# A change to a kernel

A Trainium2 kernel in raw Bass. Each change is traced through the code before it is run; then its result is given, and at the end why.

## The inputs

The reference program's inputs, by name, type and shape:

~~~text
x: float32 [16, 128, 512]
ctx_2048: float32 [16, 128, 512]
L0_attn_Wq: float32 [512, 512]
L0_attn_Wk: float32 [512, 128]
L0_attn_Wv: float32 [512, 128]
L0_attn_Wo: float32 [512, 512]
L0_attn_b_out: float32 [512]
L0_xattn_Wq: float32 [128, 128]
L0_xattn_bq: float32 [128]
L0_xattn_Wk: float32 [128, 128]
L0_xattn_bk: float32 [128]
L0_xattn_Wv: float32 [128, 128]
L0_xattn_bv: float32 [128]
L0_xattn_Wo: float32 [128, 128]
L0_xattn_bo: float32 [128]
L0_ffn_ln1_w: float32 [512]
L0_ffn_ln2_w: float32 [512]
L0_ffn_Wq: float32 [512, 512]
L0_ffn_Wk: float32 [512, 512]
L0_ffn_Wv: float32 [512, 512]
L0_ffn_Wo: float32 [512, 512]
L0_ffn_A: float32 [512, 16]
L0_ffn_B: float32 [16, 2048]
L0_ffn_W_in_base: float32 [2048, 512]
L0_ffn_W_up_base: float32 [2048, 512]
L0_ffn_W_down: float32 [512, 2048]
L1_attn_Wq: float32 [512, 512]
L1_attn_Wk: float32 [512, 512]
L1_attn_Wv: float32 [512, 512]
L1_attn_Wo: float32 [512, 512]
L1_attn_gamma: float32 [32]
L1_attn_beta: float32 [32]
L1_ffn_router_w: float32 [64, 512]
L1_ffn_router_bias: float32 [64]
L1_ffn_gate_w: float32 [64, 128, 512]
L1_ffn_up_w: float32 [64, 128, 512]
L1_ffn_down_w: float32 [64, 512, 128]
L1_ffn_sh_gate_w: float32 [2, 512, 512]
L1_ffn_sh_up_w: float32 [2, 512, 512]
L1_ffn_sh_down_w: float32 [2, 512, 512]
~~~

## The kernel

This version passes the check below. Parts that the changes do not touch are left out, as marked.

~~~python
import concourse.bass as bass
from concourse import mybir
from contextlib import ExitStack
F32 = mybir.dt.float32
BF16 = mybir.dt.bfloat16
F32R = mybir.dt.float32r
U32 = mybir.dt.uint32
ACT = mybir.ActivationFunctionType
ALU = mybir.AluOpType
AX = mybir.AxisListType
P = 128
B = 16
D = 512
# ... lines 14 to 26 left out
    def sb(self, name, shape, dt=F32):
        return self.ctx.enter_context(self.nc.sbuf_tensor(name, shape, dt))
# ... lines 29 to 39 left out
def cross_attention(nc, tag, H, x_in, q_stack, k_stack, v_rows, x_out, half_d, dt, wo_d=None, bo_d=None):
    C = P // H
    L = 512
# ... lines 43 to 45 left out
    RING = 8
# ... lines 47 to 50 left out
    MP = 3 if dt == BF16 else 2
# ... lines 52 to 66 left out
    m_dram = nc.dram_tensor(f"{tag}_m_dram", (UNITS, P, MP, 64), plain).ap()
    o_dram = nc.dram_tensor(f"{tag}_o_dram", (B, NG // SHARE, P, L), F32).ap()
    recip_dram = nc.dram_tensor(f"{tag}_recip_dram", (B, P, QW), F32).ap()
    with Phase(nc) as ph:
        sem, sb = ph.sem, ph.sb
# ... lines 72 to 75 left out
        probs = sb(f"{tag}_probs", [P, 8, L])
# ... lines 77 to 83 left out
        m_rest = sb(f"{tag}_m_rest", [P, 64])
        m_parts = sb(f"{tag}_m_parts", [P, 2, MP, 64], dt)
# ... lines 86 to 111 left out
        m_ld = [sem(f"{tag}_m_ld{i}") for i in range(2)]
# ... lines 113 to 134 left out
        with block:
            @block.sync
            def _(sp):
# ... lines 138 to 157 left out
                def send_max(it, j):
# ... lines 159 to 163 left out
                    for half in range(2):
                        for m in range(MP):
                            src = m_dram[bass.ds(u, 1), :, m, 32 * half:32 * half + 32].rearrange(
                                "o (a r) c -> (o r) a c", a=4)
                            row = 64 * half + ROWS + m
                            dst = q_st[row:row + 1, j % RING, :, :].bitcast(plain).rearrange("p h t -> p (h t)")
# ... lines 170 to 222 left out
            def _(pe):
# ... lines 224 to 253 left out
                def values(it, j, st, part):
                    u = it * RING + j
                    queries = slice(part * L // 2, (part + 1) * L // 2)
                    if part == 0:
                        if st == 0:
                            pe.wait_ge(v_placed, it * NBS + j // NG + 1)
                            if j % SHARE == 0 and begun(u):
                                pe.wait_ge(o_copied, shared(u))
                        pe.wait_ge(exp_done, u * EXPS + st * 4 + 4)
                    for i in range(2):
                        for half in range(2):
                            h = half * 2 + i
                            mm = nc.tensor.matmul(o_ps[32 * h:32 * h + 32, queries],
                                                  v_aug[:, (j // NG) % NBS, st, head_of(j, h), :],
                                                  probs[:, (st * 4 + i * 2 + half) % 8, queries],
                                                  start=(j % SHARE == 0 and st == 0 and part == 0),
                                                  stop=(last_shared(j) and st == KT - 1),
                                                  skip_group_check=True)
                    if part == 1:
                        mm.then_inc(av_done, 1)
                def project(b, bank, exps):
                    pe.wait_ge(const_ld, 16 * NCONST)
                    pe.wait_ge(o_normed, b + 1)
                    pe.wait_ge(exp_done, exps)
# ... lines 278 to 308 left out
            def _(act):
                def exps(it, j, e):
                    u = it * RING + j
                    step = u * KT + e // 4
                    act.wait_ge(st_full, u * EXPS + e + 1)
                    if e % 4 == 0 and begun(step - 1):
                        act.wait_ge(av_done, step - 1)
                    nc.scalar.activation(probs[:, e % 8, :], st_ps[:, st_bank(j, e), :], ACT.Exp).then_inc(exp_done, 1)
# ... lines 317 to 337 left out
            def _(dve):
# ... lines 339 to 352 left out
                def turn_max(it, j):
                    u = (it + j // RING) * RING + j % RING
                    dve.wait_ge(max_done, 2 * KT * (u + 1))
                    if begun(u - 1):
                        dve.wait_ge(m_step, (u - 1) * STEPS)
                    nc.vector.transpose(m_t[:, j % 2, :], maxes[:, j % 2, :]).then_inc(m_turned, 1)
                def reciprocals(b):
# ... lines 360 to 362 left out
                    nc.vector.reciprocal(recip_small[:, :], sums[:, :]).then_inc(recip_done, 1)
# ... lines 364 to 383 left out
                def finish_norm(b, i):
# ... lines 385 to 387 left out
                    nc.vector.tensor_scalar(x_new[:, i % 2, :], y[:, :], mv[:, 0:1], rstd[:, 0:1],
                                            ALU.subtract, ALU.mult).then_inc(x_done, 1)
# ... lines 390 to 423 left out
            def _(pool):
# ... lines 425 to 451 left out
                def gather_o(it, jb):
# ... lines 453 to 455 left out
                    if begun(b):
                        pool.wait_ge(recip_done, b)
# ... lines 458 to 460 left out
                    if begun(b):
                        pool.wait_ge(o_normed, b)
# ... lines 463 to 465 left out
                def spread_recip(b):
                    pool.wait_ge(recip_done, b + 1)
# ... lines 468 to 471 left out
                    src = recip_dram[bass.ds(b, 1), :, :].rearrange("o (h k) w -> (o h) (k w)", h=H)
                    src = bass.AP(src.tensor, src.offset, [list(src.ap[0]), [0, C]] + [list(a) for a in src.ap[1:]])
                    pool.sem_inc(passed_pool, 1)
                    pool.dma_start(recip[:, :], src).then_inc(recip_moved, 16)
                def normalize(b, i, rnd):
# ... lines 477 to 483 left out
                    nc.gpsimd.tensor_tensor(o_norm[:, :], o_all[:, :], recip[:, :], ALU.mult).then_inc(o_normed, 1)
                    if not PROJ:
                        pool.wait_ge(o_normed, b + 1)
# ... lines 487 to 490 left out
                def split_max(it, j):
# ... lines 492 to 494 left out
                    if begun(u - 1):
                        pool.wait_ge(m_ld[j % 2], 32 * MP * (it * (RING // 2) + j // 2))
                    pool.sem_inc(passed_pool, 1)
                    nc.gpsimd.tensor_copy(out[:, 0, :], whole).then_inc(m_step, 1)
                    pool.wait_ge(m_step, u * STEPS + 1)
                    pool.sem_inc(passed_pool, 1)
                    rest = m_rest[:, :] if MP == 3 else out[:, 1, :]
                    nc.gpsimd.tensor_tensor(rest, whole, out[:, 0, :], ALU.subtract).then_inc(m_step, 1)
                    if MP == 3:
                        pool.wait_ge(m_step, u * STEPS + 2)
                        pool.sem_inc(passed_pool, 1)
                        nc.gpsimd.tensor_copy(out[:, 1, :], rest).then_inc(m_step, 1)
                        pool.wait_ge(m_step, u * STEPS + 3)
                        pool.sem_inc(passed_pool, 1)
                        nc.gpsimd.tensor_tensor(out[:, 2, :], rest, out[:, 1, :], ALU.subtract).then_inc(m_step, 1)
                    pool.wait_ge(m_step, (u + 1) * STEPS)
# ... lines 511 to 558 left out
                store_x(B - 2, 0)
                normalize(B - 1, B - 1, B // 2 - 1)
                power(B - 1)
# ... lines 562 to 567 stand in the diff
def batches(eng, body):
    body(0, 0)
    body(1, 1)
    with eng.Fori(1, B // 2 - 1) as it:
        body(it * 2, 0)
        body(it * 2 + 1, 1)
    body(B - 2, 0)
    body(B - 1, 1)
# ... lines 576 to 582 stand in the diff
    AHEAD = 5
    BLOCKS = 2 * DK
    with Phase(nc) as ph:
        sem, sb = ph.sem, ph.sb
# ... lines 587 to 589 left out
        a_w = sb(f"{tag}_a", [P, DK, R])
        ln_w = sb(f"{tag}_ln_w", [P, 2, DK])
        ident = sb(f"{tag}_ident", [P, P])
# ... lines 593 to 602 stand in the diff
        mean_eps = sb(f"{tag}_mean_eps", [P, 1])
        rstd = sb(f"{tag}_rstd", [P, 1])
        x_rms = sb(f"{tag}_x_rms", [P, 2, D])
        x1 = sb(f"{tag}_x1", [P, 2, DK, P])
        x1_hi = sb(f"{tag}_x1_hi", [P, 2, DK, N], F32R)
        x1_lo = sb(f"{tag}_x1_lo", [P, 2, DK, N], F32R)
        h_t = sb(f"{tag}_h_t", [P, 2, DK, P])
        q_t = sb(f"{tag}_q_t", [P, 2, DK, N])
# ... lines 611 to 620 stand in the diff
        mod = sb(f"{tag}_mod", [R, 2, P])
        proj_ps = ph.ps(f"{tag}_proj", [P, 2, D])
        sc_ps = ph.ps(f"{tag}_sc", [P, NJ, D])
# ... lines 624 to 626 left out
        mask_ld = sem(f"{tag}_mask_ld")
        w_ld = [sem(f"{tag}_w_ld{i}") for i in range(4)]
        x_ld = [sem(f"{tag}_x_ld{i}") for i in range(2)]
        h_stored = [sem(f"{tag}_h_stored{i}") for i in range(2)]
# ... lines 631 to 640 stand in the diff
            return m[:, :].rearrange("p (o s) -> p o s", o=1).to_broadcast([P, DK, P])
        def tokens(n):
            return slice(n % 4 * P, (n % 4 + 1) * P)
# ... lines 644 to 647 left out
        with nc.Block() as block:
            @block.sync
            def _(sp):
                def load(n):
                    if n >= 2:
                        sp.wait_ge(rms_done, n - 1)
                    sp.dma_start(x[:, n % 2, :], x_in[n, :, :]).then_inc(x_ld[n % 2], 16)
                def store_h(n):
# ... lines 656 to 664 stand in the diff
                def load_weights(which, src):
                    if which >= 2:
                        sp.wait_ge(w_lo_done, which - 1)
                    sp.dma_start(w_raw[:, which % 2, :, :], src).then_inc(w_ld[which], 16)
                load(0)
                for dst, src in ((minus_half, half_d), (ident, ident_d)):
                    sp.dma_start(dst[:, :], src).then_inc(const_ld, 16)
# ... lines 672 to 678 stand in the diff
                for n in range(2, 10):
                    load(n)
# ... lines 681 to 701 left out
            def _(pe):
# ... lines 703 to 744 left out
                def project_v(n):
# ... lines 746 to 753 left out
                    for t, (a, w) in enumerate(((x1_hi, w_hi), (x1_hi, w_lo), (x1_lo, w_hi))):
                        for dk in range(DK):
                            mm = nc.tensor.matmul(proj_ps[:, 0, :], a[:, n // 4 % 2, dk, tokens(n)], w[:, 2, dk, :],
                                                  start=(t == 0 and dk == 0), stop=(t == 2 and dk == DK - 1))
                    mm.then_inc(v_full, 1)
                def scores(b):
                    if b % 4 == 0:
                        pe.wait_ge(qk_done, BLOCKS * (b // 4 + 1))
                    if b == 0:
                        pe.wait_ge(mask_ld, 16 * NMASK)
                    for j in range(NJ):
                        if b > 0:
                            pe.wait_ge(exp_done, 4 * (b - 1) + j + 1)
                        nc.tensor.matmul(sc_ps[:, j, :].rearrange("p (i s) -> p i s", i=DK), ident_bf[:, :],
                                         bcast(mask), start=True, stop=False, skip_group_check=True)
                    for f in range(DK):
                        for j in range(NJ):
                            r = slice(HD * j, HD * j + HD)
                            mm = nc.tensor.matmul(sc_ps[:, j, f * P:(f + 1) * P], q_t[r, b // 4 % 2, f, tokens(b)],
                                                  k_t[r, b // 4 % 2, f, tokens(b)], start=False, stop=(f == DK - 1),
                                                  skip_group_check=True)
                            if f == DK - 1:
                                mm.then_inc(s1_full, 1)
                def transpose_max(b):
# ... lines 778 to 801 stand in the diff
                        for j in range(NJ):
                            mm = nc.tensor.matmul(o_ps[HD * j:HD * j + HD, f * P:(f + 1) * P],
                                                  v[:, b % 2, (f * NJ + j) * HD:(f * NJ + j + 1) * HD],
                                                  probs[:, b % 2, j, f, :], start=True, stop=True, skip_group_check=True)
                    mm.then_inc(o_full, 1)
                    if b > 0:
                        pe.wait_ge(mod_done, b)
                    for j in range(NJ):
                        mm = nc.tensor.matmul(misc_ps[HD * j:HD * j + HD, :].rearrange("p (f t) -> p f t", f=DK),
                                              ones[:, :], probs[:, b % 2, j, :, :], start=True, stop=True,
                                              skip_group_check=True)
                    mm.then_inc(sums_full, 1)
                def modulate(b):
                    pe.wait_ge(o_normed, b + 1)
# ... lines 816 to 818 left out
                    mm.then_inc(mod_full, 1)
# ... lines 820 to 829 left out
                for f in range(DK):
                    for dk in range(DK):
                        mm = nc.tensor.matmul(misc_ps[:, f * R:(f + 1) * R], w_raw[:, 1, dk, f * P:(f + 1) * P],
                                              a_w[:, dk, :], start=(dk == 0), stop=(dk == DK - 1),
                                              skip_group_check=True)
# ... lines 835 to 838 left out
                pe.wait_ge(ones_done, 2)
                for b in range(B):
                    c = b + AHEAD
                    scores_t(b)
# ... lines 843 to 851 stand in the diff
                        project_v(b + 1)
                    if c + 4 < B:
# ... lines 854 to 856 left out
            def _(act):
# ... lines 858 to 876 left out
                def take_qk(k):
                    g, which, f = k // BLOCKS, k % BLOCKS // DK, k % DK
                    act.wait_ge(qk_full, k + 1)
                    if g >= 2 and k % BLOCKS == 0:
                        act.wait_ge(st_full, 16 * (g - 1))
                    nc.scalar.activation((q_t, k_t)[which][:, g % 2, f, :], proj_ps[:, k % 2, :], ACT.Copy,
                                         scale=(SCALE, 1.0)[which]).then_inc(qk_done, 1)
                def take_v(n):
                    act.wait_ge(v_full, n + 1)
                    if n >= 2:
                        act.wait_ge(o_full, n - 1)
                    nc.scalar.activation(v[:, n % 2, :], proj_ps[:, 0, :], ACT.Copy).then_inc(v_done, 1)
                def exps(b, j):
                    act.wait_ge(st_full, b * NJ + j + 1)
                    if b >= 2:
                        act.wait_ge(sums_full, b - 1)
                    nc.scalar.activation(probs[:, b % 2, j, :, :].rearrange("p f t -> p (f t)"), sc_ps[:, j, :],
                                         ACT.Exp).then_inc(exp_done, 1)
                def tanh(b):
                    act.wait_ge(mod_full, b + 1)
                    if b >= 2:
                        act.wait_ge(mod_stored[b % 2], b // 2 * 16)
                    nc.scalar.activation(mod[:, b % 2, :], misc_ps[0:R, 0:P], ACT.Tanh).then_inc(mod_done, 1)
# ... lines 900 to 936 left out
                        x1_high(c + 4)
                tanh(B - 1)
# ... lines 939 to 945 stand in the diff
                    if n > 0:
                        dve.wait_ge(rstd_done, n)
                    nc.vector.tensor_scalar(mean_eps[:, :], sumsq[:, :], 1.0 / D, RMS_EPS, ALU.mult, ALU.add
                                            ).then_inc(mean_done, 1)
                def weights_lo(which):
                    dve.wait_ge(w_hi_done, which + 1)
                    nc.vector.tensor_tensor(w_lo[:, which, :, :], w_raw[:, which % 2, :, :], w_hi[:, which, :, :],
                                            ALU.subtract).then_inc(w_lo_done, 1)
                def take_x(n):
                    dve.wait_ge(tr_full, n + 1)
                    src = proj_ps[:, 1, :].rearrange("p (f t) -> p f t", f=DK)
                    if n >= 2:
                        dve.wait_ge(x1_hi_done, n - 1)
                    nc.vector.tensor_tensor(x1[:, n % 2, :, :], src,
                                            ln_w[:, 0, :].rearrange("p (f o) -> p f o", o=1).to_broadcast([P, DK, P]),
                                            ALU.mult).then_inc(x1_done, 1)
                    if n >= 2:
                        dve.wait_ge(h_stored[n % 2], n // 2 * 16)
                    nc.vector.tensor_tensor(h_t[:, n % 2, :, :], src,
                                            ln_w[:, 1, :].rearrange("p (f o) -> p f o", o=1).to_broadcast([P, DK, P]),
                                            ALU.mult).then_inc(h_done, 1)
                def x1_low(n):
                    dve.wait_ge(x1_hi_done, n + 1)
                    wait_x1_free(dve, n)
                    nc.vector.tensor_tensor(x1_lo[:, n // 4 % 2, :, tokens(n)], x1[:, n % 2, :, :],
                                            x1_hi[:, n // 4 % 2, :, tokens(n)], ALU.subtract).then_inc(x1_lo_done, 1)
                def row_max(b):
                    if b >= 2:
                        dve.wait_ge(mT_full, b - 1)
                    for j in range(NJ):
                        dve.wait_ge(s1_full, b * NJ + j + 1)
                        nc.vector.tensor_reduce(maxes[:, b % 2, j * DK:(j + 1) * DK],
                                                sc_ps[:, j, :].rearrange("p (i s) -> p i s", i=DK), AX.X, ALU.max
                                                ).then_inc(max_done, 1)
# ... lines 980 to 996 stand in the diff
                        dve.wait_ge(o_normed, b)
                    nc.vector.reciprocal(recip[:, :], misc_ps[:, :]).then_inc(recip_done, 1)
                    dve.wait_ge(recip_done, b + 1)
                    if b > 0:
                        dve.wait_ge(mod_full, b)
                    nc.vector.tensor_tensor(o_norm[:, :], o_ps[:, :], recip[:, :], ALU.mult).then_inc(o_normed, 1)
# ... lines 1003 to 1018 left out
                for c in range(AHEAD):
                    mean(c + 5)
                    take_x(c + 4)
                    x1_low(c + 4)
                row_max(0)
# ... lines 1024 to 1029 stand in the diff
                    normalize(b)
                    if c + 5 < B:
                        mean(c + 5)
                    if c + 4 < B:
                        take_x(c + 4)
                        x1_low(c + 4)
            @block.gpsimd
# ... lines 1037 to 1044 left out
def grouped_attention(nc, tag, x_in, x_t_in, x_out, wq_d, wk_d, wv_d, wo_d, bo_d, perm_d, cos_d, sin_d, parity_d,
                      ident_d, half_d, ident_bf_d, mask_d, mask_t_d, ctx_in, next_w, next_bias_d, next_v_bias_d, next_cos_d,
                      next_sin_d, q_stack, k_stack, v_rows):
    KV, C, I = 8, 16, 4
    N = 4 * P
# ... lines 1050 to 1053 left out
    with Phase(nc) as ph:
        sem, sb = ph.sem, ph.sb
# ... lines 1056 to 1065 left out
        ident = sb(f"{tag}_ident", [P, P])
        ident_bf = sb(f"{tag}_ident_bf", [P, P], BF16)
        mask = sb(f"{tag}_mask", [P, P], BF16)
        mask_t = sb(f"{tag}_mask_t", [P, P], BF16)
        minus_half = sb(f"{tag}_minus_half", [P, 1])
        ones_pad = sb(f"{tag}_ones_pad", [P, 2, 32])
        ones_bf = sb(f"{tag}_ones_bf", [P, P], BF16)
# ... lines 1073 to 1079 left out
        q_t = sb(f"{tag}_q_t", [P, 2, I, N])
# ... lines 1081 to 1083 left out
        m_neg = sb(f"{tag}_m_neg", [KV * I, P])
        m_rest = sb(f"{tag}_m_rest", [KV * I, P])
        m_parts = sb(f"{tag}_m_parts", [KV * I, 3, P], BF16)
        m_row = sb(f"{tag}_m_row", [P, 2, 2, N], BF16)
        probs = sb(f"{tag}_probs", [P, 2, 4, N])
# ... lines 1089 to 1110 left out
        sc_ps = ph.ps(f"{tag}_sc", [P, 4, N])
# ... lines 1112 to 1136 left out
        def tokens(n):
            return slice(n % 4 * P, (n % 4 + 1) * P)
# ... lines 1139 to 1165 left out
        with nc.Block() as block:
            @block.sync
            def _(sp):
                def load(n):
# ... lines 1170 to 1173 left out
                    sp.dma_start(x_t[:, n // 4 % 2, :, tokens(n)], x_t_in[n, :, :, :]).then_inc(xt_ld[n % 8], 16)
# ... lines 1175 to 1178 left out
                def send_max(b):
                    sp.wait_ge(m_step, 5 * (b + 1))
                    if b >= 2:
                        sp.wait_ge(st_full, 8 * (b - 1))
                    for p in range(3):
                        sp.dma_start(m_row[p:P:32, b % 2, :, :].rearrange("j h t -> j (h t)"), m_parts[:, p, :]
                                     ).then_inc(m_ld, 16)
# ... lines 1186 to 1205 left out
                for dst, src in consts:
                    sp.dma_start(dst[:, :], src).then_inc(const_ld, 16)
# ... lines 1208 to 1244 left out
            def _(pe):
# ... lines 1246 to 1299 left out
                def project_v(g):
# ... lines 1301 to 1309 left out
                    for n in range(4):
                        for dk in range(DK):
                            mm = nc.tensor.matmul(proj_ps[:, n * P:(n + 1) * P], x_t[:, g % 2, dk, n * P:(n + 1) * P],
                                                  wv[:, dk, :], start=(dk == 0), stop=(dk == DK - 1),
                                                  skip_group_check=True)
# ... lines 1315 to 1360 left out
                def values(b):
                    pe.wait_ge(v_done, 2 * (b // 4 + 1))
                    if b > 0:
                        pe.wait_ge(o_normed, b)
                    for half in range(2):
                        pe.wait_ge(exp_done, 8 * b + 4 * half + 4)
                        for j in range(4):
                            mm = nc.tensor.matmul(o_ps[32 * j:32 * j + 32, :], v_pad[:, b // 4 % 2, b % 4, 2 * j + half, :],
                                                  probs[:, half, j, :], start=(half == 0), stop=(half == 1),
                                                  skip_group_check=True)
                    mm.then_inc(o_full, 1)
                def sums(b):
                    if b > 0:
                        pe.wait_ge(y_done, b)
                    for half in range(2):
                        for j in range(4):
                            mm = nc.tensor.matmul(misc_ps[32 * j:32 * j + 32, :], ones_pad[:, half, :],
                                                  probs[:, half, j, :], start=(half == 0), stop=(half == 1),
                                                  skip_group_check=True)
# ... lines 1380 to 1780 left out
def squared_attention(nc, tag, x_in, x_out, wq_d, wk_d, wv_d, wo_d, gamma_d, beta_d, beta_col_d, ident_d, keep_t_d,
                      eps_sum_d, head_of_d, half_d, q_parts, q_scale, q_heads):
    N = 4 * P
# ... lines 1784 to 1786 left out
    with Phase(nc) as ph:
        sem, sb = ph.sem, ph.sb
# ... lines 1789 to 1797 left out
        ident = sb(f"{tag}_ident", [P, P])
        keep_t = sb(f"{tag}_keep_t", [P, P])
# ... lines 1800 to 1807 left out
        q_t = sb(f"{tag}_q_t", [P, 2, DK, N])
# ... lines 1809 to 1815 left out
        kept = sb(f"{tag}_kept", [P, 2, NJ, DK, P])
# ... lines 1817 to 1829 left out
        sc_ps = ph.ps(f"{tag}_sc", [P, NJ, D])
# ... lines 1831 to 1853 left out
        def tokens(n):
            return slice(n % 4 * P, (n % 4 + 1) * P)
# ... lines 1856 to 1859 left out
        with nc.Block() as block:
# ... lines 1861 to 1910 left out
            def _(pe):
# ... lines 1912 to 1975 left out
                def scores(b):
# ... lines 1977 to 1981 left out
                    for f in range(DK):
                        for j in range(NJ):
                            r = slice(HD * j, HD * j + HD)
                            mm = nc.tensor.matmul(sc_ps[:, j, f * P:(f + 1) * P], k_t[r, b // 4 % 2, f, tokens(b)],
                                                  q_t[r, b // 4 % 2, f, tokens(b)], start=True, stop=True,
                                                  skip_group_check=True)
                            if f == DK - 1:
                                mm.then_inc(sc_full, 1)
                def values(b):
                    pe.wait_ge(v_done, b + 1)
                    pe.wait_ge(kept_done, (b + 1) * NJ)
                    if b > 0:
                        pe.wait_ge(o_normed, b)
                    for f in range(DK):
                        for j in range(NJ):
                            mm = nc.tensor.matmul(o_ps[HD * j:HD * j + HD, f * P:(f + 1) * P],
                                                  v[:, b % 2, (f * NJ + j) * HD:(f * NJ + j + 1) * HD],
                                                  kept[:, b % 2, j, f, :], start=True, stop=True, skip_group_check=True)
                    mm.then_inc(o_full, 1)
# ... lines 2001 to 2273 left out
            def _(pool):
                pool.wait_ge(const_ld, 16 * NCONST)
                def mask(b):
# ... lines 2277 to 2286 left out
                def split(b):
                    n = 3 * b
                    i = b % 2
                    pool.wait_ge(high_done, b + 1)
                    pool.wait_ge(scaled_done, b + 1)
                    if b > 0:
                        pool.wait_ge(split_step, n)
                    nc.gpsimd.tensor_tensor(rest[:, :], x_scaled[:, :], parts[:, i, 0, :], ALU.subtract
                                            ).then_inc(split_step, 1)
                    pool.wait_ge(split_step, n + 1)
                    if b >= 2:
                        pool.wait_ge(parts_stored[i], b // 2 * 96)
                    nc.gpsimd.tensor_copy(parts[:, i, 1, :], rest[:, :]).then_inc(split_step, 1)
                    pool.wait_ge(split_step, n + 2)
                    nc.gpsimd.tensor_tensor(parts[:, i, 2, :], rest[:, :], parts[:, i, 1, :], ALU.subtract
                                            ).then_inc(split_step, 1)
# ... lines 2303 to 2317 left out
TOPK = 4
RING = 4
def feed_forward(nc, tag, NF, h_t_in, x_in, x_out, w_in_d, w_up_d, w_down_d, half_d, mod_in=None, a_d=None,
# ... lines 2321 to 2325 left out
    N = TOK * P
    with Phase(nc) as ph:
        sem, sb = ph.sem, ph.sb
# ... lines 2329 to 2396 left out
        with nc.Block() as block:
# ... lines 2398 to 2442 left out
            def _(pe):
# ... lines 2444 to 2481 left out
                def down(n, g, f):
                    pe.wait_ge(hidden_hi_done, n + 1)
                    pe.wait_ge(hidden_lo_done, n + 1)
                    for t in range(TOK):
# ... lines 2486 to 2488 left out
                        tokens = slice(t * P, (t + 1) * P)
# ... lines 2490 to 2652 left out
            def _(pool):
# ... lines 2654 to 2658 left out
                def split(b):
                    pool.wait_ge(ctx_ld, 16 * (b + 1))
                    if begun(96 * b):
                        pool.wait_ge(parts_stored, 96 * b)
                    pool.sem_inc(passed_pool, 1)
                    nc.gpsimd.tensor_copy(parts[:, 0, :], ctx[:, :]).then_inc(split_step, 1)
                    pool.wait_ge(split_step, 4 * b + 1)
                    nc.gpsimd.tensor_tensor(rest[:, :], ctx[:, :], parts[:, 0, :], ALU.subtract).then_inc(split_step, 1)
                    pool.wait_ge(split_step, 4 * b + 2)
                    pool.sem_inc(passed_pool, 1)
                    nc.gpsimd.tensor_copy(parts[:, 1, :], rest[:, :]).then_inc(split_step, 1)
                    pool.wait_ge(split_step, 4 * b + 3)
                    nc.gpsimd.tensor_tensor(parts[:, 2, :], rest[:, :], parts[:, 1, :], ALU.subtract
                                            ).then_inc(split_step, 1)
# ... lines 2673 to 2684 left out
CAP = 64
SLOTS = E * CAP
NSEL = B * TOPK
def mixture(nc, tag, x_in, out, y_mid, y_rows, rw_d, rbias_d, ident_d, before_d, ones_d, iota_d, lane_d,
# ... lines 2689 to 2696 left out
    N = TOK * P
    x_rows = x_in.rearrange("b t d -> (b t) d")
    with Phase(nc) as ph:
        sem, sb = ph.sem, ph.sb
# ... lines 2701 to 2703 left out
        ident = sb(f"{tag}_ident", [P, P])
# ... lines 2705 to 2738 left out
        probs, counts, pair = shifted, biased, prefix
# ... lines 2740 to 2753 left out
        kept = sb(f"{tag}_kept", [P, B, TOPK])
# ... lines 2755 to 2824 left out
        with nc.Block() as block:
# ... lines 2826 to 2892 left out
            def _(pe):
# ... lines 2894 to 2926 left out
                def down(n):
# ... lines 2928 to 2930 left out
                    for t in range(TOK):
                        if f == 0 and g > 0:
                            pe.wait_ge(y_done, (g - 1) * TOK + t + 1)
                        tokens = slice(t * P, (t + 1) * P)
# ... lines 2935 to 2971 left out
                def e_gate_up(n):
# ... lines 2973 to 2975 left out
                    for bank, w, taken, full in ((gate_ps, e_gate_w[i], es_done, eg_full),
# ... lines 2977 to 2981 left out
                        for e in range(2):
                            tokens = slice(e * CAP, (e + 1) * CAP)
# ... lines 2984 to 2988 left out
                def e_down(n):
# ... lines 2990 to 2992 left out
                    for e in range(2):
                        tokens = slice(e * CAP, (e + 1) * CAP)
# ... lines 2995 to 3151 left out
            def _(dve):
# ... lines 3153 to 3250 left out
                def lanes():
                    nonlocal done
                    for k in range(TOPK):
                        nc.vector.tensor_scalar(by_token[k][:, 0, :, :], onehot[:, k, :, :], lane[:, 0:1], None,
                                                ALU.mult).then_inc(step, 1)
                    done += TOPK
                    dve.wait_ge(step, done)
                def bases():
                    nonlocal done
                    for k in range(TOPK):
                        nc.vector.tensor_tensor(by_token[k][:, 1, :, :], onehot[:, k, :, :],
                                                per_tile(tile_base[:, :]), ALU.mult).then_inc(step, 1)
# ... lines 3263 to 3273 left out
                def weight_sums():
                    dve.wait_ge(exp_done, 1)
# ... lines 3276 to 3281 left out
                def share_weights():
# ... lines 3283 to 3286 left out
                    nc.vector.tensor_tensor(sel_w[:, :, :], sel_p[:, :, :], sel_inv[:, :].rearrange(
                        "p (b o) -> p b o", o=1).to_broadcast([P, B, TOPK]), ALU.mult).then_inc(weights_ready, 1)
                def hide(n):
# ... lines 3290 to 3297 left out
                    nc.vector.tensor_tensor(hidden_lo[:, n % 2, :], hidden[:, n % 2, :], hidden_hi[:, n % 2, :],
                                            ALU.subtract).then_inc(hidden_lo_done, 1)
# ... lines 3300 to 3316 left out
                def statistics(n, a):
# ... lines 3318 to 3325 left out
                    nc.vector.tensor_scalar(mean_neg[:, i:i + 1], mv[:, i, 0:1], -1.0, None, ALU.mult).then_inc(ln_step, 1)
# ... lines 3327 to 3454 left out
def decoder(nc, i, out):
# ... lines 3456 to 3460 left out
    grouped_attention(nc, "a0", i["x"], i["x_t"], x1, i["a0_wq"], i["a0_wk"], i["a0_wv"], i["a0_wo"], i["a0_bo"],
                      i["rope_perm"], i["a0_cos"], i["a0_sin"], i["a0_parity"], i["ident"], i["half"], i["ident_bf"],
                      i["mask"], i["mask_t"], i["ctx"], [i["c0_wq"], i["c0_wk"], i["c0_wv"]], i["c0_bqk"], i["c0_bv"],
                      i["c0_cos"], i["c0_sin"], q, k, v)
    cross_attention(nc, "c0", 8, x1, q, k, v, x2, i["half"], F32R, i["c0_wo"], i["c0_bo"])
# ... lines 3466 to 3472 stand in the diff
                      i["a1_beta_col"], i["ident"], i["keep_t"], i["eps_sum"], i["head_of"], i["half"], q1, 8 ** -0.5, 16)
    cross_attention(nc, "c1", 16, x4, q1, k1, i["ctx_t"], x5, i["half"], BF16)
    y_mid, rows = dram("f1_y_mid", (B // 2, P, D)), dram("f1_rows", (SLOTS + 1, D))
    mixture(nc, "f1", x5, out, y_mid, rows, i["f1_rw"], i["f1_rbias"], i["ident"], i["earlier"], i["ones_bf"],
            i["iota"], i["lane"], i["tile_base"], i["f1_win"], i["f1_wup"], i["f1_wdown"], i["f1_gate"],
            i["f1_up"], i["f1_down"], i["half"])
def kernel(**inputs):
    import numpy as np
# ... lines 3481 to 3484 left out
    w = {name: np.asarray(a) for name, a in inputs.items()}
# ... lines 3486 to 3517 left out
    a["a1_beta"] = np.broadcast_to(w["L1_attn_beta"], (P, 32))
    a["a1_beta_col"] = np.tile(w["L1_attn_beta"], 4).reshape(P, 1)
    a["f1_rw"] = rows(w["L1_ffn_router_w"].T)
    a["f1_rbias"] = np.broadcast_to(w["L1_ffn_router_bias"], (P, E))
# ... lines 3522 to 3527 left out
    c = np.arange(P)
    a["ident"] = np.eye(P, dtype=np.float32)
    a["ident_bf"] = a["ident"].astype(ml_dtypes.bfloat16)
    a["half"] = np.full((P, 1), -0.5, np.float32)
    a["mask"] = np.where(c[None, :] > c[:, None], -1e30, 0.0).astype(ml_dtypes.bfloat16)
    a["mask_t"] = a["mask"].T
    a["head_of"] = (c[:, None] // 32 == np.arange(4)[None, :]).astype(np.float32)
    a["eps_sum"] = np.where(c[:, None] // 32 == c[None, :] // 32, np.float32(LN_EPS), np.float32(0))
    a["keep_t"] = np.triu(np.ones((P, P), np.float32))
    a["earlier"] = (c[:, None] < c[None, :]).astype(ml_dtypes.bfloat16)
    a["ones_bf"] = np.ones((P, P), ml_dtypes.bfloat16)
    a["iota"] = np.broadcast_to(np.arange(E, dtype=np.float32), (P, E))
    a["lane"] = c[:, None].astype(np.float32)
    a["tile_base"] = np.broadcast_to(np.arange(B, dtype=np.float32) * P, (P, B))
    a["a0_parity"] = (c[:, None] // 16 % 2 == np.arange(2)[None, :]).astype(np.float32)
    inv_freq = (1.0 / 10000.0 ** (np.arange(0, 16, 2, dtype=np.float32) / np.float32(16))).astype(np.float32)
    angle = np.arange(D, dtype=np.float32)[None, :] * inv_freq[:, None]
    cos = np.tile(np.concatenate([np.cos(angle), np.cos(angle)]), (8, 1)).astype(np.float32)
    sin = np.tile(np.concatenate([-np.sin(angle), np.sin(angle)]), (8, 1)).astype(np.float32)
    for name, t in (("cos", cos), ("sin", sin)):
        a[f"a0_{name}"] = np.concatenate([np.tile(t[:, :P] / 4, (1, 4)), t[:, :P]], 1)
        a[f"c0_{name}"] = np.concatenate([t / 4, t], 1)
# ... lines 3550 to 3561 left out
~~~

## The check

Each version is built for the chip and then run in the instruction-level simulator with its race detector on. The run must end, and the outputs must be finite and agree with the reference within bounds. A version can fail by a data race, a semaphore race, a deadlock, NaN or inf, wrong values, a read of memory that it has not written, or a refusal by the build. The simulator fills memory that was never written with NaN and refuses most reads of bytes that still belong to an earlier tile.

## Change 1, to the kernel above

~~~diff
--- before.py
+++ after.py
@@ -562,6 +562,7 @@
                 store_x(B - 1, B - 1)
                 pool.wait_ge(x_stored, 16 * B)
 RMS_EPS = 1e-6
+LARGEST = 3e38
 HEADS, HD = 16, 32
 DK = D // P
 NJ = P // HD
@@ -576,7 +577,7 @@
 def before(b, n):
     return not isinstance(b, int) or b + n < B
 def gate_attention(nc, tag, x_in, h_t_out, mod_out, wq_d, wk_d, wv_d, wo_d, a_d, ln_d, ident_d, half_d,
-                   ident_bf_d, mask_d, mask_t_d):
+                   ident_bf_d, mask_d, keep_t_d):
     R = 16
     SCALE = HD ** -0.5
     N = 4 * P
@@ -593,10 +594,10 @@
         minus_half = sb(f"{tag}_minus_half", [P, 1])
         ident_bf = sb(f"{tag}_ident_bf", [P, P], BF16)
         mask = sb(f"{tag}_mask", [P, P], BF16)
-        mask_t = sb(f"{tag}_mask_t", [P, P], BF16)
+        keep_t = sb(f"{tag}_keep_t", [P, P])
         wo_a = sb(f"{tag}_wo_a", [P, DK, R])
         ones = sb(f"{tag}_ones", [P, HD])
-        ones_bf = sb(f"{tag}_ones_bf", [P, P], BF16)
+        ones_r = sb(f"{tag}_ones_r", [P, P], F32R)
         x = sb(f"{tag}_x", [P, 2, D])
         squares = sb(f"{tag}_squares", [P, D])
         sumsq = sb(f"{tag}_sumsq", [P, 1])
@@ -611,10 +612,8 @@
         k_t = sb(f"{tag}_k_t", [P, 2, DK, N])
         v = sb(f"{tag}_v", [P, 2, D])
         maxes = sb(f"{tag}_maxes", [P, 2, HEADS])
-        m_neg = sb(f"{tag}_m_neg", [HEADS, P])
-        m_rest = sb(f"{tag}_m_rest", [HEADS, P])
-        m_parts = sb(f"{tag}_m_parts", [HEADS, 3, P], BF16)
-        m_row = sb(f"{tag}_m_row", [P, 2, D], BF16)
+        m_parts = sb(f"{tag}_m_parts", [HEADS, 2, P], F32R)
+        m_row = sb(f"{tag}_m_row", [P, 2, D], F32R)
         probs = sb(f"{tag}_probs", [P, 2, NJ, DK, P])
         recip = sb(f"{tag}_recip", [P, D])
         o_norm = sb(f"{tag}_o_norm", [P, D])
@@ -631,10 +630,10 @@
         mod_stored = [sem(f"{tag}_mod_stored{i}") for i in range(2)]
         names = ("ones_done w_hi_done w_lo_done wo_a_full wo_a_done sumsq_done mean_done rstd_done rms_done tr_full "
                  "x1_done x1_hi_done x1_lo_done h_done qk_full qk_done v_full v_done s1_full max_done mT_full m_step m_ld "
-                 "st_full exp_done o_full sums_full recip_done o_normed mod_full mod_done").split()
+                 "st_full exp_done kept_done o_full sums_full recip_done o_normed mod_full mod_done").split()
         (ones_done, w_hi_done, w_lo_done, wo_a_full, wo_a_done, sumsq_done, mean_done, rstd_done, rms_done, tr_full,
          x1_done, x1_hi_done, x1_lo_done, h_done, qk_full, qk_done, v_full, v_done, s1_full, max_done, mT_full, m_step,
-         m_ld, st_full, exp_done, o_full, sums_full, recip_done, o_normed, mod_full, mod_done) = [
+         m_ld, st_full, exp_done, kept_done, o_full, sums_full, recip_done, o_normed, mod_full, mod_done) = [
              sem(f"{tag}_{n}") for n in names]
         NCONST, NMASK = 3, 3
         def bcast(m):
@@ -656,9 +655,10 @@
                     sp.wait_ge(h_done, n + 1)
                     sp.dma_start(h_t_out[n, :, :, :], h_t[:, n % 2, :, :]).then_inc(h_stored[n % 2], 16)
                 def send_max(b):
-                    sp.wait_ge(m_step, 5 * (b + 1))
-                    for p in range(3):
-                        sp.dma_start(m_row[p:P:HD, b % 2, :], m_parts[:, p, :]).then_inc(m_ld, 16)
+                    sp.wait_ge(m_step, 2 * (b + 1))
+                    for p in range(2):
+                        sp.dma_start(m_row[p:P:HD, b % 2, :].bitcast(F32), m_parts[:, p, :].bitcast(F32)
+                                     ).then_inc(m_ld, 16)
                 def store_mod(b):
                     sp.wait_ge(mod_done, b + 1)
                     sp.dma_start(mod_out[b, :, :], mod[:, b % 2, :]).then_inc(mod_stored[b % 2], 16)
@@ -672,7 +672,7 @@
                 sp.dma_start(ln_w[:, :, :], ln_d).then_inc(const_ld, 16)
                 load_weights(0, wq_d)
                 load(1)
-                for dst, src in ((ident_bf, ident_bf_d), (mask, mask_d), (mask_t, mask_t_d)):
+                for dst, src in ((ident_bf, ident_bf_d), (mask, mask_d), (keep_t, keep_t_d)):
                     sp.dma_start(dst[:, :], src).then_inc(mask_ld, 16)
                 load_weights(1, wk_d)
                 sp.dma_start(a_w[:, :, :], a_d).then_inc(w_ld[3], 16)
@@ -778,24 +778,20 @@
                     pe.wait_ge(max_done, (b + 1) * NJ)
                     nc.tensor.transpose(sc_ps[0:HEADS, 0, 0:P], maxes[:, b % 2, :], ident[:, :]).then_inc(mT_full, 1)
                 def scores_t(b):
-                    for j in range(NJ):
-                        if j == 0:
-                            pe.wait_ge(m_step, 5 * b + 1)
-                        nc.tensor.matmul(sc_ps[:, j, :].rearrange("p (i s) -> p i s", i=DK), ident_bf[:, :],
-                                         bcast(mask_t), start=True, stop=False, skip_group_check=True)
+                    pe.wait_ge(m_step, 2 * (b + 1))
                     for f in range(DK):
                         for j in range(NJ):
                             r = slice(HD * j, HD * j + HD)
                             nc.tensor.matmul(sc_ps[:, j, f * P:(f + 1) * P], k_t[r, b // 4 % 2, f, tokens(b)],
-                                             q_t[r, b // 4 % 2, f, tokens(b)], start=False, stop=False,
+                                             q_t[r, b // 4 % 2, f, tokens(b)], start=(f == 0), stop=False,
                                              skip_group_check=True)
-                    pe.wait_ge(m_ld, 48 * (b + 1))
+                    pe.wait_ge(m_ld, 32 * (b + 1))
                     for j in range(NJ):
-                        nc.tensor.matmul(sc_ps[:, j, :], ones_bf[HD * j:HD * j + 3, :], m_row[HD * j:HD * j + 3, b % 2, :],
+                        nc.tensor.matmul(sc_ps[:, j, :], ones_r[HD * j:HD * j + 2, :], m_row[HD * j:HD * j + 2, b % 2, :],
                                          start=False, stop=True, skip_group_check=True).then_inc(st_full, 1)
                 def values(b):
                     pe.wait_ge(v_done, b + 1)
-                    pe.wait_ge(exp_done, (b + 1) * NJ)
+                    pe.wait_ge(kept_done, (b + 1) * NJ)
                     if b > 0:
                         pe.wait_ge(o_normed, b)
                     for f in range(DK):
@@ -843,9 +839,9 @@
                     project_first(c)
                     if b > 0:
                         modulate(b - 1)
-                    values(b)
                     if b + 1 < B:
                         scores(b + 1)
+                    values(b)
                     project_second(c)
                     if b + 1 < B:
                         transpose_max(b + 1)
@@ -939,7 +935,7 @@
             @block.vector
             def _(dve):
                 nc.vector.memset(ones[:, :], 1.0).then_inc(ones_done, 1)
-                nc.vector.memset(ones_bf[:, :], 1.0).then_inc(ones_done, 1)
+                nc.vector.memset(ones_r[:, :].bitcast(F32), 1.0).then_inc(ones_done, 1)
                 dve.wait_ge(const_ld, 16 * NCONST)
                 def mean(n):
                     dve.wait_ge(sumsq_done, n + 1)
@@ -980,17 +976,20 @@
                 def split_max(b):
                     dve.wait_ge(mT_full, b + 1)
                     if b > 0:
-                        dve.wait_ge(m_ld, 48 * b)
-                    nc.vector.tensor_scalar(m_neg[:, :], sc_ps[0:HEADS, 0, 0:P], -1.0, None, ALU.mult).then_inc(m_step, 1)
-                    dve.wait_ge(m_step, b * 5 + 1)
-                    nc.vector.tensor_copy(m_parts[:, 0, :], m_neg[:, :]).then_inc(m_step, 1)
-                    dve.wait_ge(m_step, b * 5 + 2)
-                    nc.vector.tensor_tensor(m_rest[:, :], m_neg[:, :], m_parts[:, 0, :], ALU.subtract).then_inc(m_step, 1)
-                    dve.wait_ge(m_step, b * 5 + 3)
-                    nc.vector.tensor_copy(m_parts[:, 1, :], m_rest[:, :]).then_inc(m_step, 1)
-                    dve.wait_ge(m_step, b * 5 + 4)
-                    nc.vector.tensor_tensor(m_parts[:, 2, :], m_rest[:, :], m_parts[:, 1, :], ALU.subtract
-                                            ).then_inc(m_step, 1)
+                        dve.wait_ge(m_ld, 32 * b)
+                    turned = sc_ps[0:HEADS, 0, 0:P]
+                    nc.vector.tensor_scalar(m_parts[:, 0, :], turned, -1.0, None, ALU.mult).then_inc(m_step, 1)
+                    dve.wait_ge(m_step, b * 2 + 1)
+                    nc.vector.scalar_tensor_tensor(out=m_parts[:, 1, :], in0=turned, scalar=-1.0, in1=m_parts[:, 0, :],
+                                                   op0=ALU.mult, op1=ALU.subtract).then_inc(m_step, 1)
+                def keep(b):
+                    if b == 0:
+                        dve.wait_ge(mask_ld, 16 * NMASK)
+                    for j in range(NJ):
+                        dve.wait_ge(exp_done, b * NJ + j + 1)
+                        kept = probs[:, b % 2, j, :, :]
+                        nc.vector.scalar_tensor_tensor(out=kept, in0=kept, scalar=LARGEST, in1=bcast(keep_t),
+                                                       op0=ALU.min, op1=ALU.mult).then_inc(kept_done, 1)
                 def normalize(b):
                     dve.wait_ge(sums_full, b + 1)
                     if b > 0:
@@ -1024,6 +1023,7 @@
                 split_max(0)
                 for b in range(B):
                     c = b + AHEAD
+                    keep(b)
                     if b + 1 < B:
                         row_max(b + 1)
                         split_max(b + 1)
@@ -3466,7 +3466,7 @@
     q1, k1 = dram("c1_q", (B, 16, 48, D), BF16), dram("c1_k", (B, 16, 48, D), BF16)
     h_t, mod = dram("f0_h_t", (B, P, DK, P)), dram("f0_mod", (B, 16, P))
     gate_attention(nc, "g0", x2, h_t, mod, i["f0_wq"], i["f0_wk"], i["f0_wv"], i["f0_wo"], i["f0_a"], i["f0_ln"],
-                   i["ident"], i["half"], i["ident_bf"], i["mask"], i["mask_t"])
+                   i["ident"], i["half"], i["ident_bf"], i["mask"], i["keep_t"])
     feed_forward(nc, "f0", 16, h_t, x2, x3, i["f0_win"], i["f0_wup"], i["f0_wdown"], i["half"], mod,
                  i["f0_a3"], i["f0_b3"], ctx_in=i["ctx"], k_parts=k1, k_heads=16)
     squared_attention(nc, "a1", x3, x4, i["a1_wq"], i["a1_wk"], i["a1_wv"], i["a1_wo"], i["a1_gamma"], i["a1_beta"],
~~~

### Trace

1. Hunks, in order.
 - A constant `LARGEST = 3e38`.
 - Parameter `mask_t_d` becomes `keep_t_d`.
 - SBUF: `mask_t` becomes `keep_t` (fp32) and `ones_bf` becomes `ones_r` (F32R). `m_neg` and `m_rest` go, `m_parts` has two F32R parts, `m_row` is F32R.
 - A new semaphore `kept_done`.
 - `send_max` runs two DMAs, with counts of 2 and 32.
 - The `keep_t` load replaces the `mask_t` load on `mask_ld`.
 - `scores_t` loses its mask matmuls; its start flag moves to `f == 0`.
 - `values` waits on `kept_done`, and is issued after `scores(b + 1)`.
 - DVE gets a two-step `split_max`, a new `keep(b)` and its call.
 - The call site passes `i["keep_t"]`.

2. Names and space. `a["keep_t"] = np.triu(...)` is fp32 [128,128], and the new tile has that shape and dtype. The count `NMASK = 3` still matches three DMAs. The names and semaphores lists both gain `kept_done` in the same position. Per partition, `keep_t` adds 256 B, `ones_r` 256, `m_parts` 256 and `m_row` 2048, while `m_neg` and `m_rest` free 1024: about 1.8 KB net. The phase total is not printed. Other uses of the removed names, if any, would lie in lines left out.

3. Is the bank state right without the mask matmul? For bank j, `start=(f == 0)` on the first matmul clears the bits of the whole 2 KiB bank on all four quadrants, since M=128. For f=1,2,3 the columns f*128.. have clear bits, so `start=False` overwrites. The final `ones_r` matmul covers all 512 columns, whose bits are now set, and adds. This is the rule the Trainium skill gives on its PSUM page. The interleaving over j touches different banks, and each bank receives only row tile j here, so two row tiles do not share a bank within this stage.

4. Who still reads those banks when `scores_t(b)` starts? Bank 0 holds the transposed maxima, read by both DVE ops of `split_max`. The new `pe.wait_ge(m_step, 2 * (b + 1))` covers both reads: 2 at b=0, 16 at b=7, 32 at b=15. The old 5*b+1 would have covered only the first read, which was then the only one. Banks 1 to 3 were read by `row_max`, covered by `pe.wait_ge(max_done, (b + 1) * NJ)` in `transpose_max`.

5. `split_max` arithmetic. Part 0 is F32R(-m). Part 1 is (turned * -1) - part 0, the residual. One input is PSUM and the other SBUF, within the one-PSUM-input limit. The read-after-write on part 0 is held by `dve.wait_ge(m_step, b * 2 + 1)`: 1, 15, 31. The next write of `m_parts` waits `m_ld >= 32 * b`, which is two DMAs of 16 for each earlier trip. Two DMAs share `m_ld`, but every wait takes the full total. `send_max(b+1)` needs `m_step` of b+1, which follows `m_ld >= 32*(b+1)`, so later DMAs cannot fill the count.

6. `m_row[b % 2]` reuse. It was read by `scores_t(b-2)`. `send_max(b)` needs `split_max(b)`, hence `mT_full` for b, issued on PE after those matmuls; matmuls complete in program order. The rows HD*j and HD*j+1 are both written (p=0,1), and the matmul reads exactly `HD * j:HD * j + 2`. No unwritten row is read.

7. Operand legality. Both sides of the last matmul are F32R with K=2 at partitions 0, 32, 64, 96. DMA source and destination are both bitcast to F32, so HWDGE makes no cast. The memset of `ones_r` goes through an F32 view; 1.0 is exact in any rounding. Whether the builder insists on an F32R-typed producer the Trainium skill does not say; the DMA destination in `cross_attention` is bitcast to `plain` in a comparable way, though a memset is not a DMA. This stays a small residual risk.

8. `keep`: the result of `k_t` as stationary has key on partitions and query in columns. `triu` keeps column >= row, i.e. query >= key, the complement of the old `mask_t`. `bcast(keep_t)` is [P, DK, P], matching `probs[:, b % 2, j, :, :]`. Both SBUF inputs start at partition 0, so no quadrant mismatch. The op is in place on identical elements.

9. Overflow? Exponents of future keys are no longer masked and may exceed the row maximum. An overflow to +inf would become `min(inf, 3e38) * 0 = 0`, finite. With RMS-normalised inputs and scale 32**-0.5 a difference above 88 looks unlikely, though the data are not visible. Kept entries have exponent at most about 0, and the largest of each row about 0, so the sum stays at least about 1. Rounding in the maximum scales numerator and sum alike.

10. Ordering on `probs`. `keep(b)` waits `exp_done >= 4b+j+1`: 1..4 at b=0, 61..64 at b=15. `values(b)` waits `kept_done >= 4(b+1)`. `exps(b+2)` waits `sums_full >= b+1`, which follows `values(b)` on PE, hence `keep(b)`. ACT, DVE and PE are therefore chained for that half of the buffer. `keep_t` is covered by `mask_ld >= 48` at b=0 on DVE itself.

11. The move of `scores(b + 1)` before `values(b)`. It overwrites bank j after `exp_done >= 4*b + j + 1`, so `exps(b, j)` has read it; `keep` reads SBUF only. The old `exp_done` wait in `values` therefore leaves no hole in bank reuse.

12. Can the new order deadlock? At b=0: PE `scores_t(0)`, `scores(1)` waits for `exps(0)`; DVE `keep(0)` waits for the same, then `row_max(1)` waits for `scores(1)`, which does not depend on DVE's work from `keep(0)` on. `values(0)` gets `kept_done` from `keep(0)`. `transpose_max(1)` follows, then `split_max(1)`, then `normalize(0)` on `sums_full`. At b=7, `values(7)` also needs `o_normed >= 7`, from `normalize(6)` in the previous DVE trip, and `mod_done >= 7`, whose `modulate(6)` precedes both calls. At b=15 there are no scores; `keep(15)` then `normalize(15)`. For (b+1)%4==0, `scores` needs `qk_done`; it stands on the same side of `project_first` and `project_second` as formerly. ACT's loop is left out, but the printed `exps`, `tanh` and `take_v` wait on nothing that `values(b)` alone would supply before `exps(b)`.

13. Weighing. No certain fault appears. The riskiest new access is the in-place DVE write of `probs` between ACT and PE, closed by `pe.wait_ge(kept_done, (b + 1) * NJ)` and the later `sums_full` wait. Remaining doubts are a build check on the `ones_r` memset, an unseen ACT order, and an inf in flight. The forecast is a pass.

Verdict before the run: it passes the check (chance of passing: 82 in 100).

### Result

The version produced NaN or inf.

~~~text
NonfiniteError: dt.float32@g0_sc_set:[[2048, 128], [1, 512]]_acted has 1927 nonfinite elements, 2.94036865234375%
~~~

## Trying a fix

The message gives 1927 of 65536 elements of one exp result over `g0_sc`, 128 partitions by 512 columns; the cut text names neither bank nor block. The activation in `exps` reads that shape. Dropping the `mask_t` matmuls from `scores_t` leaves future keys at score minus m, where m is the maximum over allowed keys only, so nothing bounds them. Above about 88.7, fp32 exp is infinite. The count is no multiple of 128, so scattered overflow is likelier than a bad row. Step 9 called such exponents unlikely and relied on `ALU.min` in `keep`, but the activation's result is checked before DVE runs. A repair must bound the exponent before exp and leave allowed exponents, near or below 0, alone. A maximum over all keys could underflow a whole allowed row; the mask matmuls would undo the change. DVE therefore caps each bank.

~~~diff
--- before.py
+++ after.py
@@ -563,5 +563,5 @@
                 pool.wait_ge(x_stored, 16 * B)
 RMS_EPS = 1e-6
-LARGEST = 3e38
+LARGEST = 80.0
 HEADS, HD = 16, 32
 DK = D // P
@@ -631,8 +631,8 @@
         names = ("ones_done w_hi_done w_lo_done wo_a_full wo_a_done sumsq_done mean_done rstd_done rms_done tr_full "
                  "x1_done x1_hi_done x1_lo_done h_done qk_full qk_done v_full v_done s1_full max_done mT_full m_step m_ld "
-                 "st_full exp_done kept_done o_full sums_full recip_done o_normed mod_full mod_done").split()
+                 "st_full capped_done exp_done kept_done o_full sums_full recip_done o_normed mod_full mod_done").split()
         (ones_done, w_hi_done, w_lo_done, wo_a_full, wo_a_done, sumsq_done, mean_done, rstd_done, rms_done, tr_full,
          x1_done, x1_hi_done, x1_lo_done, h_done, qk_full, qk_done, v_full, v_done, s1_full, max_done, mT_full, m_step,
-         m_ld, st_full, exp_done, kept_done, o_full, sums_full, recip_done, o_normed, mod_full, mod_done) = [
+         m_ld, st_full, capped_done, exp_done, kept_done, o_full, sums_full, recip_done, o_normed, mod_full, mod_done) = [
              sem(f"{tag}_{n}") for n in names]
         NCONST, NMASK = 3, 3
@@ -884,5 +884,5 @@
                     nc.scalar.activation(v[:, n % 2, :], proj_ps[:, 0, :], ACT.Copy).then_inc(v_done, 1)
                 def exps(b, j):
-                    act.wait_ge(st_full, b * NJ + j + 1)
+                    act.wait_ge(capped_done, b * NJ + j + 1)
                     if b >= 2:
                         act.wait_ge(sums_full, b - 1)
@@ -984,4 +984,8 @@
                                                    op0=ALU.mult, op1=ALU.subtract).then_inc(m_step, 1)
                 def keep(b):
+                    for j in range(NJ):
+                        dve.wait_ge(st_full, b * NJ + j + 1)
+                        nc.vector.tensor_scalar(sc_ps[:, j, :], sc_ps[:, j, :], LARGEST, None, ALU.min
+                                                ).then_inc(capped_done, 1)
                     if b == 0:
                         dve.wait_ge(mask_ld, 16 * NMASK)
@@ -989,6 +993,5 @@
                         dve.wait_ge(exp_done, b * NJ + j + 1)
                         kept = probs[:, b % 2, j, :, :]
-                        nc.vector.scalar_tensor_tensor(out=kept, in0=kept, scalar=LARGEST, in1=bcast(keep_t),
-                                                       op0=ALU.min, op1=ALU.mult).then_inc(kept_done, 1)
+                        nc.vector.tensor_tensor(kept, kept, bcast(keep_t), ALU.mult).then_inc(kept_done, 1)
                 def normalize(b):
                     dve.wait_ge(sums_full, b + 1)
~~~

Every exp input is now at most 80, so its result stays near 5.5e34 or below, and `keep_t` zeroes future keys. `st_full` and `capped_done` order matmul, cap and exp on each bank; `exp_done` still guards reuse by `scores(b + 1)`. No SBUF is added, only one semaphore. The main risk is ACT's unseen loop: `exps(b)` now needs DVE to finish its previous trip, which could close a cycle. That looks unlikely, so a pass is expected. Chance of passing: 80 in 100.

The patched version passed the check.

The run confirms that capping the scores before `ACT.Exp` removes the nonfinite results, and that the added wait closes no cycle; the patched version was not run on a chip. The patch cures the fault and keeps the masking by `keep_t`. Each exponential now also waits for a DVE pass over its PSUM bank, and so for DVE to reach `keep(b)`. That the `keep_t` product alone, without `ALU.min`, suffices was tested only together with the cap.

## Why change 1 failed

The deciding rule is that in this check an activation's own result has to be finite, not merely what is left of it after masking. It comes from the message, which names an activation result; the check as printed lists NaN or inf as a fault. In the passing kernel the -1e30 of `mask_t` protected the same activation: later keys reached it with an exponent so low that Exp gives 0.

On a chip, not run, the code's `min` then `mult` by 0 would turn +inf into 0, so likely only the checker objects.

The trace in hindsight. Step 9 went wrong. It asked the right question, then closed it twice without proof: +inf "would become `min(inf, 3e38) * 0 = 0`, finite", and a difference above 88 "looks unlikely, though the data are not visible".

The first answer looks only past `keep`, yet the check lists NaN or inf as a fault, and the activation writes it before `keep` runs. The second rests on unseen weights and data; normalising x does not by itself keep the difference below 88, since q and k also depend on the projection weights.

The printed code gave the warning: `scores` still adds `mask`, `scores_t` no longer adds `mask_t`, and `scalar=LARGEST` with `op0=ALU.min` serves no purpose unless Exp can overflow. The last step listed "an inf in flight" and ranked it as a remaining doubt.

The counts of steps 2, 4 and 10 hold on recount. The patched version keeps the `ones_r` memset and passes, so that doubt of step 7 did not come true in this check, nor did the doubt about ACT's unseen order.

To carry over. When a mask moves from before an exponential to after it, check whether the subtracted maximum, a cap or known data still keep every exponent below the overflow point, about 88.7 in fp32. A clamp after the exponential does not satisfy a check on the exponential's own output.
